# Token embedding, gated scan mixer and block-quantised linear layer with residuals

A Trainium2 kernel in raw Bass, and a series of changes to it. Each change is traced through the code, then its result is given.

The kernel gathers embedding rows for each sequence, normalises them, projects them, applies a four-tap convolution, a tanh gate and a decay scan, then projects back, normalises again, rounds to a small block-scaled grid and applies a linear layer. Work is software-pipelined: step s runs the main part of sequence s, the second normalisation and quantisation of s - 1, the linear layer and store of s - 2, and prepares s + 1. A lead-in step, two unrolled steps, a hardware loop of four steps per trip and a few unrolled last steps cover all sequences. Five engine programs run side by side; matmul operands are split into a high and a low part, and PSUM is divided into `psT`, `psU`, `psZ` and `psO`, two banks each. Only semaphores order the engines, and the waited counts are computed from the step number.

## The inputs

The reference program's inputs, by name, type and shape:

~~~text
x: int32 [32, 512]
L0_tok_weight: float32 [50257, 256]
L0_tok_keep_mask: float32 [50257, 1]
L0_attn_in_proj_w: float32 [768, 256]
L0_attn_conv_w: float32 [512, 1, 4]
L0_attn_conv_b: float32 [512]
L0_attn_x_proj_w: float32 [128, 512]
L0_attn_dt_proj_w: float32 [512, 512]
L0_attn_dt_proj_b: float32 [512]
L0_attn_A_log: float32 [512, 64]
L0_attn_D: float32 [512]
L0_attn_out_proj_w: float32 [256, 512]
L0_ffn_weight: float32 [256, 256]
L0_ffn_bias: float32 [256]
~~~

## The kernel

This version passes the check below.

~~~python
from contextlib import ExitStack
import math
import concourse.bass as bass
from concourse import mybir
F32 = mybir.dt.float32
F32R = mybir.dt.float32r
F8 = mybir.dt.float8e4
I32 = mybir.dt.int32
ALU = mybir.AluOpType
ACT = mybir.ActivationFunctionType
AX = mybir.AxisListType
P = 128
LN_EPS = 1e-5
DECAY = 0.9
BLOCK = 32
FP6_MAX = 7.5
SCALE_FLOOR = 1e-30
OUT_SCALE = 0.25 * 0.1
TO_F8 = 2.0 ** -6
NUDGE = 2.0 ** -20
def lm_tower_kernel(nc, x, table, in_wT, conv_w, conv_b, dt_wT, dt_b, out_wT, ffn_w, ffn_b, out):
    NSEQ, _, C = x.shape
    T = C * P
    D = table.shape[1] - 1
    DI = dt_wT.shape[0]
    TAPS = conv_w.shape[2]
    M = DI // P
    KD = D // P
    NB = D // BLOCK
    RING = 4
    assert T == 512 and KD == 2 and M == 4 and C == 4 and TAPS == 4 and NSEQ % RING == 0
    out_rows = out.rearrange("s (c p) d -> s p c d", p=P)
    with ExitStack() as ctx:
        def sb(name, shape, dt=F32):
            return ctx.enter_context(nc.sbuf_tensor(name, shape, dt))
        def psum(name, shape):
            return ctx.enter_context(nc.psum_tensor(name, shape, F32))
        def sem(name):
            return ctx.enter_context(nc.semaphore(name))
        in_hi, in_lo = sb("in_hi", [P, KD, DI + D], F32R), sb("in_lo", [P, KD, DI + D], F32R)
        dt_hi, dt_lo = sb("dt_hi", [P, M, DI], F32R), sb("dt_lo", [P, M, DI], F32R)
        ow_hi, ow_lo = sb("ow_hi", [P, M, D], F32R), sb("ow_lo", [P, M, D], F32R)
        ffn_hi, ffn_lo = sb("ffn_hi", [P, KD, D], F32R), sb("ffn_lo", [P, KD, D], F32R)
        bias = sb("bias", [P, D])
        cw = sb("cw", [P, M, TAPS])
        cb = sb("cb", [P, M])
        dtb = sb("dtb", [P, M])
        gate_b = sb("gate_b", [P, M])
        ident = sb("ident", [P, P])
        decay = sb("decay", [P, T])
        neg_half = sb("neg_half", [P, C])
        ids = sb("ids", [P, 2, C], I32)
        rows = sb("rows", [P, RING, C, D + 1])
        h = rows[:, :, :, 0:D]
        n1 = sb("n1", [P, C, D])
        nT_hi, nT_lo = sb("nT_hi", [P, 2, KD, T], F32R), sb("nT_lo", [P, 2, KD, T], F32R)
        u = sb("u", [P, M, T])
        u_hi, u_lo = sb("u_hi", [P, M, T], F32R), sb("u_lo", [P, M, T], F32R)
        g = sb("g", [P, M, T])
        y = sb("y", [P, M, T])
        y_hi, y_lo = sb("y_hi", [P, M, T], F32R), sb("y_lo", [P, M, T], F32R)
        h2 = sb("h2", [P, 2, C, D])
        n2 = sb("n2", [P, C, D])
        q8 = sb("q8", [P, C * NB, BLOCK], F8)
        xd = sb("xd", [P, C, D])
        xT_hi, xT_lo = sb("xT_hi", [P, KD, T], F32R), sb("xT_lo", [P, KD, T], F32R)
        stats1, stats2 = sb("stats1", [P, C, 6]), sb("stats2", [P, C, 6])
        mv1, mv2 = sb("mv1", [P, C, 2]), sb("mv2", [P, C, 2])
        ve1, ve2 = sb("ve1", [P, C]), sb("ve2", [P, C])
        rstd1, rstd2 = sb("rstd1", [P, C]), sb("rstd2", [P, C])
        nmr1, nmr2 = sb("nmr1", [P, C]), sb("nmr2", [P, C])
        amax, bscale, brecip = sb("amax", [P, C * NB]), sb("bscale", [P, C * NB]), sb("brecip", [P, C * NB])
        in_stage = g[:].rearrange("p m t -> p (m t)")[:, 0:KD * (DI + D)].rearrange("p (k o) -> p k o", k=KD)
        dt_stage = y
        ow_stage = sb("ow_stage", [P, M, D])
        fw = h2[:, 0, 0:KD, :]
        fv = h2[:, 0, KD:2 * KD, :]
        fq_near = h2[:, 1, 0:KD, :]
        fq_low = h2[:, 1, KD:2 * KD, :]
        fmid = n2[:, 0:KD, :]
        fabove = n2[:, KD:2 * KD, :]
        fd = xd[:, 0:KD, :]
        psT = psum("psT", [P, KD, T])
        psU = psum("psU", [P, 2, T])
        psZ = psum("psZ", [P, 2, T])
        psO = psum("psO", [P, C, D])
        psO_tiles = psO[:].rearrange("p (b c) d -> p b (c d)", b=2)
        psZ_chunks = psZ[:].rearrange("p b (c d) -> p (b c) d", d=D)
        in_loaded, dt_loaded, ow_loaded, small_loaded, ffn_loaded, bias_loaded = (
            sem(n) for n in ("in_loaded", "dt_loaded", "ow_loaded", "small_loaded", "ffn_loaded", "bias_loaded"))
        zeroed, ident_ready, const_ready = sem("zeroed"), sem("ident_ready"), sem("const_ready")
        in_hi_ready, in_lo_ready = sem("in_hi_ready"), sem("in_lo_ready")
        dt_hi_ready, dt_lo_ready = sem("dt_hi_ready"), sem("dt_lo_ready")
        ow_hi_ready, ow_lo_ready = sem("ow_hi_ready"), sem("ow_lo_ready")
        gate_b_ready = sem("gate_b_ready")
        ffn_step, ffn_t_psum, ffn_hi_ready, ffn_lo_ready = (
            sem(n) for n in ("ffn_step", "ffn_t_psum", "ffn_hi_ready", "ffn_lo_ready"))
        ids_loaded = [sem(f"ids_loaded{b}") for b in range(2)]
        gathered = [sem(f"gathered{b}") for b in range(RING)]
        stored = [sem(f"stored{b}") for b in range(2)]
        GATHERS = C * 16
        h_ready, bn1_done, aggr1_done, var1_ready, rstd1_ready, nmr1_ready, n1_ready, t1_psum = (
            sem(n) for n in ("h_ready", "bn1_done", "aggr1_done", "var1_ready", "rstd1_ready", "nmr1_ready",
                             "n1_ready", "t1_psum"))
        h_chunk, n1_chunk = sem("h_chunk"), sem("n1_chunk")
        nT_hi_ready, nT_lo_ready = sem("nT_hi_ready"), sem("nT_lo_ready")
        u_psum = [sem(f"u_psum{m}") for m in range(M)]
        tap3_done = [sem(f"tap3_done{m}") for m in range(M)]
        tap2_done = [sem(f"tap2_done{m}") for m in range(M)]
        tap1_done = [sem(f"tap1_done{m}") for m in range(M)]
        u_ready = [sem(f"u_ready{m}") for m in range(M)]
        u_hi_ready = [sem(f"u_hi_ready{m}") for m in range(M)]
        u_lo_ready = [sem(f"u_lo_ready{m}") for m in range(M)]
        z_psum = [sem(f"z_psum{m}") for m in range(M)]
        tanh_ready = [sem(f"tanh_ready{m}") for m in range(M)]
        gated = [sem(f"gated{m}") for m in range(M)]
        y_ready = [sem(f"y_ready{m}") for m in range(M)]
        y_hi_ready = [sem(f"y_hi_ready{m}") for m in range(M)]
        y_lo_ready = [sem(f"y_lo_ready{m}") for m in range(M)]
        o_psum = [sem(f"o_psum{b}") for b in range(2)]
        h2_ready = [sem(f"h2_ready{b}") for b in range(2)]
        bn2_done, aggr2_done, var2_ready, rstd2_ready, nmr2_ready, n2_ready = (
            sem(n) for n in ("bn2_done", "aggr2_done", "var2_ready", "rstd2_ready", "nmr2_ready", "n2_ready"))
        amax_ready, bscale_ready, brecip_ready, q_ready, xd_ready, t2_psum = (
            sem(n) for n in ("amax_ready", "bscale_ready", "brecip_ready", "q_ready", "xd_ready", "t2_psum"))
        xT_hi_ready, xT_lo_ready = sem("xT_hi_ready"), sem("xT_lo_ready")
        bias_added, f_psum, result_ready = sem("bias_added"), sem("f_psum"), sem("result_ready")
        def f32(ap):
            return ap.bitcast(F32)
        def later(v):
            return not isinstance(v, int) or v > 0
        class Step:
            def __init__(self, s, r, turn):
                self.s, self.r, self.turn = s, r % RING, turn
                self.b, self.nb = r % 2, (r + 1) % 2
                known = isinstance(s, int)
                self.main = not known or 0 <= s < NSEQ
                self.back = not known or 0 <= s - 1 < NSEQ
                self.tail = not known or 0 <= s - 2 < NSEQ
                self.front = not known or s + 1 < NSEQ
                self.gather = not known or 0 <= s and s + 2 < NSEQ
                self.first = known and s == 0
                self.second = known and s == 1
                self.back_parts = (0, 1) if known and s - 1 == NSEQ - 1 else (None,)
                self.tail_parts = (0, 1) if known and s - 2 == NSEQ - 1 else (None,)
            def ring(self, k):
                return (self.r + k) % RING, self.turn + (self.r + k) // RING + 1
            def pair(self, k):
                return 2 * self.turn + (self.r + k) // 2 + 1
        def span(part):
            return slice(0, C) if part is None else slice(part * C // 2, (part + 1) * C // 2)
        def token_span(part):
            return slice(span(part).start * P, span(part).stop * P)
        def block_span(part):
            return slice(span(part).start * NB, span(part).stop * NB)
        def linear_psum(st):
            return psO if st.main else psZ_chunks
        def xd_psum(part):
            return psU if part == 1 else psT
        def u_psum_tile(st, m):
            return psO_tiles[:, m - 2, :] if st.first and m >= 2 else psU[:, m % 2, :]
        lead_in = Step(-1, -1 % RING, -1)
        def steps(eng, step):
            first = 2
            for s in range(0, first):
                step(Step(s, s % RING, s // RING))
            turns = (NSEQ - first - 2) // RING
            with eng.Fori(0, turns) as turn:
                for r in range(first, first + RING):
                    step(Step(RING * turn + r, r, turn + r // RING))
            for s in range(first + RING * turns, NSEQ + 2):
                step(Step(s, s % RING, s // RING))
        block = ctx.enter_context(nc.Block())
        @block.sync
        def _(sp):
            sp.dma_start(ids[:, 0, :], x[0]).then_inc(ids_loaded[0], 16)
            sp.dma_start(in_stage, in_wT.rearrange("(k p) o -> p k o", p=P)).then_inc(in_loaded, 16)
            sp.dma_start(ids[:, 1, :], x[1]).then_inc(ids_loaded[1], 16)
            sp.dma_start(fw, ffn_w.rearrange("(t p) k -> p t k", p=P)).then_inc(ffn_loaded, 16)
            sp.wait_ge(gathered[0], GATHERS)
            sp.dma_start(dt_stage[:], dt_wT.rearrange("(k p) o -> p k o", p=P)).then_inc(dt_loaded, 16)
            sp.dma_start(ow_stage[:], out_wT.rearrange("(k p) o -> p k o", p=P)).then_inc(ow_loaded, 16)
            sp.dma_start(cw[:], conv_w).then_inc(small_loaded, 16)
            sp.dma_start(cb[:], conv_b).then_inc(small_loaded, 16)
            sp.dma_start(dtb[:], dt_b).then_inc(small_loaded, 16)
            sp.dma_start(bias[:], ffn_b.partition_broadcast(P)).then_inc(bias_loaded, 16)
            def step(st):
                s = st.s
                if st.gather:
                    ring, turn = st.ring(0)
                    sp.wait_ge(gathered[ring], GATHERS * turn)
                    sp.dma_start(ids[:, st.b, :], x[s + 2]).then_inc(ids_loaded[st.b], 16)
                if st.tail:
                    for part in st.tail_parts:
                        sp.wait_ge(result_ready, s - 1 + (part or 0))
                        sp.dma_start(out_rows[s - 2][:, span(part)],
                                     h2[:, st.b, span(part)]).then_inc(stored[st.b], 16)
            steps(sp, step)
            sp.wait_ge(stored[0], 16 * (NSEQ // 2))
            sp.wait_ge(stored[1], 16 * (NSEQ // 2 + 1))
        @block.gpsimd
        def _(pool):
            pool.memset(ident[:], 0.0).then_inc(zeroed, 1)
            pool.memset(decay[:], DECAY).then_inc(const_ready, 1)
            pool.memset(neg_half[:], -0.5).then_inc(const_ready, 1)
            pool.wait_ge(zeroed, 1)
            pool.affine_select(out=ident[:], in_=ident[:], compare_op=ALU.not_equal, fill=1.0, base=0,
                               pattern=[[-1, P]], channel_multiplier=1).then_inc(ident_ready, 1)
            def gather(b, ring):
                for c in range(C):
                    at = bass.IndirectOffsetOnAxis(ap=ids[:, b, c:c + 1], axis=0)
                    pool.indirect_dma_start(out=rows[:, ring, c, :], out_offset=None, in_=table,
                                            in_offset=at).then_inc(gathered[ring], 16)
            for n in range(2):
                pool.wait_ge(ids_loaded[n], 16)
                gather(n, n)
            pool.wait_ge(const_ready, 2)
            def step(st):
                s = st.s
                def split_y(m, s):
                    pool.wait_ge(y_hi_ready[m], s + 1)
                    if m == 0 and later(s):
                        pool.wait_ge(o_psum[1], s)
                    pool.tensor_tensor(y_lo[:, m, :], y[:, m, :], f32(y_hi[:, m, :]),
                                       ALU.subtract).then_inc(y_lo_ready[m], 1)
                def split_u(m):
                    pool.wait_ge(u_hi_ready[m], s + 1)
                    if m == 0 and later(s):
                        pool.wait_ge(z_psum[M - 1], s)
                    pool.tensor_tensor(u_lo[:, m, :], u[:, m, :], f32(u_hi[:, m, :]),
                                       ALU.subtract).then_inc(u_lo_ready[m], 1)
                if st.back:
                    split_y(M - 1, s - 1)
                if st.main:
                    split_u(0)
                    split_u(1)
                if st.tail:
                    for part in st.tail_parts:
                        pool.wait_ge(n2_ready, s - 1 + (part or 0))
                        cs = h2[:, st.b, span(part)]
                        pool.tensor_tensor(cs, cs, bias[:].unsqueeze(1).to_broadcast([P, cs.shape[1], D]),
                                           ALU.add).then_inc(bias_added, 1)
                if st.main:
                    split_u(2)
                    split_u(3)
                if st.gather:
                    pool.wait_ge(ids_loaded[st.b], 16 * st.pair(2))
                    if later(s - 1):
                        pool.wait_ge(h2_ready[1], s - 1)
                if st.back:
                    for part in st.back_parts:
                        cs = span(part)
                        pool.wait_ge(var2_ready, s + (part or 0))
                        pool.tensor_tensor(rstd2[:, cs], ve2[:, cs], neg_half[:, cs],
                                           ALU.pow).then_inc(rstd2_ready, 1)
                if st.front:
                    pool.wait_ge(var1_ready, s + 2)
                    pool.tensor_tensor(rstd1[:], ve1[:], neg_half[:], ALU.pow).then_inc(rstd1_ready, 1)
                if st.gather:
                    gather(st.b, st.ring(2)[0])
                if st.main:
                    for m in range(M - 1):
                        split_y(m, s)
            step(lead_in)
            pool.wait_ge(dt_hi_ready, 1)
            pool.tensor_tensor(dt_lo[:], dt_stage[:], f32(dt_hi[:]), ALU.subtract).then_inc(dt_lo_ready, 1)
            pool.wait_ge(bias_loaded, 16)
            steps(pool, step)
        @block.scalar
        def _(act):
            act.wait_ge(in_loaded, 16)
            act.activation(in_hi[:], in_stage, ACT.Copy).then_inc(in_hi_ready, 1)
            def dt_proj_hi():
                act.wait_ge(dt_loaded, 16)
                act.activation(dt_hi[:], dt_stage[:], ACT.Copy).then_inc(dt_hi_ready, 1)
            def out_proj_hi():
                act.wait_ge(ow_loaded, 16)
                act.activation(ow_hi[:], ow_stage[:], ACT.Copy, scale=OUT_SCALE).then_inc(ow_hi_ready, 1)
            def linear_hi():
                act.wait_ge(ffn_t_psum, 1)
                act.activation(ffn_hi[:], psT[:, :, 0:D], ACT.Copy).then_inc(ffn_hi_ready, 1)
            def step(st):
                s, nb = st.s, st.nb
                def first_tap(m):
                    act.wait_ge(u_psum[m], s + 1)
                    if later(s):
                        act.wait_ge(gated[m], s)
                    act.activation(u[:, m, :], u_psum_tile(st, m), ACT.Identity, bias=cb[:, m:m + 1],
                                   scale=cw[:, m, TAPS - 1:TAPS]).then_inc(tap3_done[m], 1)
                def split_u(m):
                    act.wait_ge(u_ready[m], s + 1)
                    if m == 0 and later(s):
                        act.wait_ge(z_psum[M - 1], s)
                    act.activation(u_hi[:, m, :], u[:, m, :], ACT.Copy).then_inc(u_hi_ready[m], 1)
                def tanh(m):
                    act.wait_ge(z_psum[m], s + 1)
                    if later(s):
                        act.wait_ge(y_ready[m], s)
                    act.activation(g[:, m, :], psZ[:, m % 2, :], ACT.Tanh, bias=gate_b[:, m:m + 1],
                                   scale=0.5).then_inc(tanh_ready[m], 1)
                def split_y(m, s=s):
                    act.wait_ge(y_ready[m], s + 1)
                    if m == 0 and later(s):
                        act.wait_ge(o_psum[1], s)
                    act.activation(y_hi[:, m, :], y[:, m, :], ACT.Copy).then_inc(y_hi_ready[m], 1)
                def mask_rows():
                    ring, turn = st.ring(1)
                    act.wait_ge(gathered[ring], GATHERS * turn)
                    for c in range(C):
                        ins = act.activation(h[:, ring, c, :], h[:, ring, c, :], ACT.Copy,
                                             scale=rows[:, ring, c, D:D + 1])
                        if st is lead_in and c < C - 1:
                            ins.then_inc(h_chunk, 1)
                    ins.then_inc(h_ready, 1)
                def normalise1():
                    ring = st.ring(1)[0]
                    act.wait_ge(nmr1_ready, s + 2)
                    if later(s + 1):
                        act.wait_ge(t1_psum, s + 1)
                    for c in range(C):
                        ins = act.activation(n1[:, c, :], h[:, ring, c, :], ACT.Identity, bias=nmr1[:, c:c + 1],
                                             scale=rstd1[:, c:c + 1])
                        if st is lead_in and c < C - 1:
                            ins.then_inc(n1_chunk, 1)
                    ins.then_inc(n1_ready, 1)
                def normalise2(part):
                    act.wait_ge(nmr2_ready, s + (part or 0))
                    if later(s - 1):
                        act.wait_ge(q_ready, s - 1)
                    for c in range(C)[span(part)]:
                        ins = act.activation(n2[:, c, :], h2[:, nb, c, :], ACT.Identity, bias=nmr2[:, c:c + 1],
                                             scale=rstd2[:, c:c + 1])
                    ins.then_inc(n2_ready, 1)
                if st.main:
                    first_tap(0)
                if st.back:
                    split_y(M - 1, s - 1)
                if st.main:
                    first_tap(1)
                if st.tail:
                    for part in st.tail_parts:
                        act.wait_ge(t2_psum, s - 1 + (part or 0))
                        t = token_span(part)
                        act.activation(xT_hi[:, :, t], xd_psum(part)[:, :, t], ACT.Copy).then_inc(xT_hi_ready, 1)
                if st.second:
                    linear_hi()
                if st.first:
                    first_tap(2)
                    first_tap(3)
                if st.main:
                    split_u(0)
                    split_u(1)
                if st.main and not st.first:
                    first_tap(2)
                    first_tap(3)
                if st.front:
                    mask_rows()
                if st.main:
                    split_u(2)
                    split_u(3)
                    tanh(0)
                if st.back:
                    for part in st.back_parts:
                        normalise2(part)
                if st.main:
                    tanh(1)
                    split_y(0)
                if st.front:
                    normalise1()
                if st is lead_in:
                    dt_proj_hi()
                if st.main:
                    split_y(1)
                    tanh(2)
                if st.front:
                    act.wait_ge(t1_psum, s + 2)
                    if later(s):
                        act.wait_ge(o_psum[1], s)
                    act.activation(nT_hi[:, nb], psT[:], ACT.Copy).then_inc(nT_hi_ready, 1)
                if st.main:
                    tanh(3)
                    split_y(2)
            step(lead_in)
            out_proj_hi()
            act.wait_ge(small_loaded, 48)
            act.wait_ge(in_lo_ready, 1)
            act.wait_ge(gate_b_ready, 1)
            steps(act, step)
        @block.vector
        def _(dve):
            def blocks(ap):
                return ap.rearrange("p c (b k) -> p (c b) k", k=BLOCK)
            def spread(ap):
                return ap.unsqueeze(2).to_broadcast([P, ap.shape[1], BLOCK])
            dve.wait_ge(in_hi_ready, 1)
            dve.tensor_tensor(in_lo[:], in_stage, f32(in_hi[:]), ALU.subtract).then_inc(in_lo_ready, 1)
            def out_proj_lo():
                dve.wait_ge(ow_hi_ready, 1)
                dve.scalar_tensor_tensor(ow_lo[:], ow_stage[:], OUT_SCALE, f32(ow_hi[:]), ALU.mult,
                                         ALU.subtract).then_inc(ow_lo_ready, 1)
            nw = KD * NB
            def weight_neighbours():
                dve.wait_ge(ffn_loaded, 16)
                dve.tensor_reduce(amax[:, 0:nw], blocks(fw), AX.X, ALU.max,
                                  apply_absolute_value=True).then_inc(ffn_step, 1)
                dve.wait_ge(ffn_step, 1)
                dve.tensor_scalar(bscale[:, 0:nw], amax[:, 0:nw], 1.0 / FP6_MAX, SCALE_FLOOR, ALU.mult,
                                  ALU.max).then_inc(ffn_step, 1)
                dve.wait_ge(ffn_step, 2)
                dve.reciprocal(brecip[:, 0:nw], bscale[:, 0:nw]).then_inc(ffn_step, 1)
                dve.wait_ge(ffn_step, 3)
                dve.scalar_tensor_tensor(blocks(fv), blocks(fw), TO_F8, spread(brecip[:, 0:nw]), ALU.mult,
                                         ALU.mult).then_inc(ffn_step, 1)
                dve.wait_ge(ffn_step, 4)
                dve.tensor_copy(q8[:, 0:nw, :], blocks(fv), saturate=False).then_inc(ffn_step, 1)
                dve.tensor_scalar(q8[:, nw:2 * nw, :], blocks(fv), -NUDGE * TO_F8, None, ALU.add,
                                  saturate=False).then_inc(ffn_step, 1)
                dve.wait_ge(ffn_step, 5)
                dve.tensor_copy(blocks(fq_near), q8[:, 0:nw, :]).then_inc(ffn_step, 1)
                dve.wait_ge(ffn_step, 6)
                dve.tensor_copy(blocks(fq_low), q8[:, nw:2 * nw, :]).then_inc(ffn_step, 1)
            def compare_weight():
                dve.wait_ge(ffn_step, 8)
                dve.tensor_tensor(fmid, fq_near, fq_low, ALU.add).then_inc(ffn_step, 1)
                dve.tensor_tensor(fd, fq_near, fq_low, ALU.subtract).then_inc(ffn_step, 1)
                dve.wait_ge(ffn_step, 9)
                dve.scalar_tensor_tensor(fabove, fv, 2.0, fmid, ALU.mult, ALU.is_gt).then_inc(ffn_step, 1)
            def choose_weight():
                dve.wait_ge(ffn_step, 11)
                dve.tensor_tensor(fd, fd, fabove, ALU.mult).then_inc(ffn_step, 1)
                dve.wait_ge(ffn_step, 12)
                dve.tensor_tensor(fq_low, fq_low, fd, ALU.add).then_inc(ffn_step, 1)
                dve.wait_ge(ffn_step, 13)
                dve.scalar_tensor_tensor(blocks(fw), blocks(fq_low), 1.0 / TO_F8, spread(bscale[:, 0:nw]),
                                         ALU.mult, ALU.mult).then_inc(ffn_step, 1)
            def linear_lo():
                dve.wait_ge(ffn_hi_ready, 1)
                dve.tensor_tensor(ffn_lo[:], psT[:, :, 0:D], f32(ffn_hi[:]), ALU.subtract).then_inc(ffn_lo_ready, 1)
            def step(st):
                s, nb = st.s, st.nb
                def convolve(*order):
                    done = (tap3_done, tap2_done, tap1_done, u_ready)
                    for i, m in enumerate(order):
                        back = 1 + order[:i].count(m)
                        dve.wait_ge(done[back - 1][m], s + 1)
                        dve.scalar_tensor_tensor(u[:, m, back:T], u_psum_tile(st, m)[:, 0:T - back],
                                                 cw[:, m, TAPS - 1 - back:TAPS - back], u[:, m, back:T],
                                                 ALU.mult, ALU.add).then_inc(done[back][m], 1)
                def add_h(half):
                    dve.wait_ge(o_psum[half], s)
                    cs = slice(half * C // 2, (half + 1) * C // 2)
                    dve.tensor_tensor(h2[:, nb, cs, :], h[:, st.ring(-1)[0], cs, :], psO[:, cs, :],
                                      ALU.add).then_inc(h2_ready[half], 1)
                    dve.wait_ge(h2_ready[half], s)
                    for c in range(half * C // 2, (half + 1) * C // 2):
                        ins = dve.bn_stats(stats2[:, c, :], h2[:, nb, c, :])
                    if half == 1 or st.back_parts[0] is not None:
                        ins.then_inc(bn2_done, 1)
                def variance2(part):
                    dve.wait_ge(const_ready, 2)
                    dve.wait_ge(bn2_done, s + (part or 0))
                    for c in range(C)[span(part)]:
                        ins = dve.bn_aggr(mv2[:, c, :], stats2[:, c, :])
                    ins.then_inc(aggr2_done, 1)
                    dve.wait_ge(aggr2_done, s + (part or 0))
                    dve.tensor_scalar(ve2[:, span(part)], mv2[:, span(part), 1], LN_EPS, None,
                                      ALU.add).then_inc(var2_ready, 1)
                def mean_term2(part):
                    cs = span(part)
                    dve.wait_ge(rstd2_ready, s + (part or 0))
                    dve.scalar_tensor_tensor(nmr2[:, cs], mv2[:, cs, 0], -1.0, rstd2[:, cs], ALU.mult,
                                             ALU.mult).then_inc(nmr2_ready, 1)
                def block_max(part):
                    dve.wait_ge(n2_ready, s + (part or 0))
                    dve.tensor_reduce(amax[:, block_span(part)], blocks(n2[:, span(part)]), AX.X, ALU.max,
                                      apply_absolute_value=True).then_inc(amax_ready, 1)
                def block_scale(part):
                    bs = block_span(part)
                    dve.wait_ge(amax_ready, s + (part or 0))
                    dve.tensor_scalar(bscale[:, bs], amax[:, bs], 1.0 / FP6_MAX, SCALE_FLOOR, ALU.mult,
                                      ALU.max).then_inc(bscale_ready, 1)
                def inverse_scale(part):
                    bs = block_span(part)
                    if later(s - 1):
                        dve.wait_ge(t2_psum, s - 1)
                    dve.wait_ge(bscale_ready, s + (part or 0))
                    dve.reciprocal(brecip[:, bs], bscale[:, bs]).then_inc(brecip_ready, 1)
                def round_to_grid(part):
                    bs = block_span(part)
                    dve.wait_ge(const_ready, 2)
                    dve.wait_ge(brecip_ready, s + (part or 0))
                    dve.scalar_tensor_tensor(q8[:, bs], blocks(n2[:, span(part)]), TO_F8, spread(brecip[:, bs]),
                                             ALU.mult, ALU.mult, saturate=False).then_inc(q_ready, 1)
                def dequantise(part):
                    bs = block_span(part)
                    dve.wait_ge(const_ready, 2)
                    dve.wait_ge(q_ready, s + (part or 0))
                    dve.scalar_tensor_tensor(blocks(xd[:, span(part)]), q8[:, bs], 1.0 / TO_F8,
                                             spread(bscale[:, bs]), ALU.mult, ALU.mult).then_inc(xd_ready, 1)
                def split_xT(part):
                    t = token_span(part)
                    dve.wait_ge(xT_hi_ready, s - 1 + (part or 0))
                    dve.tensor_tensor(xT_lo[:, :, t], xd_psum(part)[:, :, t], f32(xT_hi[:, :, t]),
                                      ALU.subtract).then_inc(xT_lo_ready, 1)
                def add_linear(part):
                    cs = span(part)
                    dve.wait_ge(bias_added, s - 1 + (part or 0))
                    dve.wait_ge(f_psum, s - 1 + (part or 0))
                    dve.tensor_tensor(h2[:, st.b, cs], h2[:, st.b, cs], linear_psum(st)[:, cs, :],
                                      ALU.add).then_inc(result_ready, 1)
                def gate(m):
                    dve.wait_ge(tanh_ready[m], s + 1)
                    dve.scalar_tensor_tensor(g[:, m, :], g[:, m, :], 3.0, u[:, m, :], ALU.add,
                                             ALU.mult).then_inc(gated[m], 1)
                def scan(m):
                    dve.wait_ge(gated[m], s + 1)
                    if later(s):
                        dve.wait_ge(y_lo_ready[m], s)
                    dve.tensor_tensor_scan(y[:, m, :], decay[:], g[:, m, :], 0.0, ALU.mult,
                                           ALU.add).then_inc(y_ready[m], 1)
                if not st.main and st is not lead_in:
                    if st.back:
                        split_xT(None)
                        add_h(0)
                        variance2(0)
                        mean_term2(0)
                        add_h(1)
                        variance2(1)
                        block_max(0)
                        mean_term2(1)
                        block_scale(0)
                        inverse_scale(0)
                        round_to_grid(0)
                        dequantise(0)
                        block_max(1)
                        block_scale(1)
                        inverse_scale(1)
                        round_to_grid(1)
                        dequantise(1)
                        add_linear(None)
                    else:
                        split_xT(0)
                        split_xT(1)
                        add_linear(0)
                        add_linear(1)
                    return
                if st.main:
                    convolve(0, 1, 0, 1, 0, 1)
                if st.back:
                    add_h(0)
                if st.main:
                    convolve(2, 2, 3, 2, 3, 3)
                if st.back:
                    add_h(1)
                    variance2(None)
                if st.tail:
                    split_xT(None)
                if st.second:
                    linear_lo()
                if st.back:
                    mean_term2(None)
                if st.front:
                    if st is not lead_in:
                        dve.wait_ge(h_ready, s + 2)
                    for c in range(C):
                        if st is lead_in and c < C - 1:
                            dve.wait_ge(h_chunk, c + 1)
                        elif st is lead_in:
                            dve.wait_ge(h_ready, 1)
                        ins = dve.bn_stats(stats1[:, c, :], h[:, st.ring(1)[0], c, :])
                    ins.then_inc(bn1_done, 1)
                if st.main:
                    gate(0)
                if st.front:
                    dve.wait_ge(const_ready, 2)
                    dve.wait_ge(bn1_done, s + 2)
                    for c in range(C):
                        ins = dve.bn_aggr(mv1[:, c, :], stats1[:, c, :])
                    ins.then_inc(aggr1_done, 1)
                    dve.wait_ge(aggr1_done, s + 2)
                    dve.tensor_scalar(ve1[:], mv1[:, :, 1], LN_EPS, None, ALU.add).then_inc(var1_ready, 1)
                if st.main:
                    scan(0)
                if st.back:
                    block_max(None)
                if st.front:
                    dve.wait_ge(rstd1_ready, s + 2)
                    dve.scalar_tensor_tensor(nmr1[:], mv1[:, :, 0], -1.0, rstd1[:], ALU.mult,
                                             ALU.mult).then_inc(nmr1_ready, 1)
                if st is lead_in:
                    weight_neighbours()
                    compare_weight()
                if st.back:
                    block_scale(None)
                if st.main:
                    gate(1)
                if st.back:
                    inverse_scale(None)
                if st.main:
                    scan(1)
                if st.first:
                    choose_weight()
                if st.tail:
                    add_linear(None)
                if st.back:
                    round_to_grid(None)
                if st.back and not st.front:
                    dequantise(None)
                if st.main:
                    gate(2)
                if st.front:
                    dve.wait_ge(nT_hi_ready, s + 2)
                    if later(s):
                        dve.wait_ge(o_psum[1], s)
                    dve.tensor_tensor(nT_lo[:, nb], psT[:], f32(nT_hi[:, nb]), ALU.subtract).then_inc(nT_lo_ready, 1)
                if st.main:
                    scan(2)
                if st.back and st.front:
                    dequantise(None)
                if st.main:
                    gate(3)
                    if st.tail:
                        dve.wait_ge(stored[st.b], 16 * st.pair(-2))
                    scan(3)
            step(lead_in)
            dve.wait_ge(small_loaded, 48)
            dve.tensor_scalar(gate_b[:], dtb[:], 0.5, -0.5 * math.log(2.0), ALU.mult, ALU.add).then_inc(gate_b_ready, 1)
            out_proj_lo()
            dve.wait_ge(dt_lo_ready, 1)
            steps(dve, step)
        @block.tensor
        def _(pe):
            pe.wait_ge(ident_ready, 1)
            def transpose_weight():
                pe.wait_ge(ffn_step, 14)
                pe.wait_ge(nT_lo_ready, 2)
                for t in range(KD):
                    for k in range(KD):
                        ins = pe.transpose(psT[:, k, t * P:(t + 1) * P], fw[:, t, k * P:(k + 1) * P], ident[:])
                ins.then_inc(ffn_t_psum, 1)
            def step(st):
                s, b, nb = st.s, st.b, st.nb
                def in_proj(m):
                    if m == 0:
                        pe.wait_ge(nT_hi_ready, s + 1)
                    if m >= 2:
                        if not st.first:
                            pe.wait_ge(u_ready[m - 2], s + 1)
                    elif later(s):
                        pe.wait_ge(u_ready[m + 2], s)
                    o = slice(m * P, (m + 1) * P)
                    tile = u_psum_tile(st, m)
                    for k in range(KD):
                        pe.matmul(tile, in_hi[:, k, o], nT_hi[:, b, k, :], start=(k == 0), stop=False)
                        pe.matmul(tile, in_lo[:, k, o], nT_hi[:, b, k, :], start=False, stop=False)
                        if m == 0 and k == 0:
                            pe.wait_ge(nT_lo_ready, s + 1)
                        ins = pe.matmul(tile, in_hi[:, k, o], nT_lo[:, b, k, :], start=False,
                                        stop=(k == KD - 1))
                    ins.then_inc(u_psum[m], 1)
                def out_proj(half):
                    if half == 0 and later(s - 2):
                        pe.wait_ge(xd_ready, s - 1)
                    chunks = range(C)[span(half)]
                    r = slice(DI, DI + D)
                    for c in chunks:
                        t = slice(c * P, (c + 1) * P)
                        for k in range(KD):
                            pe.matmul(psO[:, c, :], nT_hi[:, nb, k, t], in_hi[:, k, r],
                                      start=(k == 0 and c == chunks[0]), stop=False)
                            pe.matmul(psO[:, c, :], nT_hi[:, nb, k, t], in_lo[:, k, r], start=False, stop=False)
                            pe.matmul(psO[:, c, :], nT_lo[:, nb, k, t], in_hi[:, k, r], start=False, stop=False)
                        for k in range(M - 1):
                            if c == 0:
                                pe.wait_ge(y_hi_ready[k], s)
                                pe.wait_ge(y_lo_ready[k], s)
                            pe.matmul(psO[:, c, :], y_hi[:, k, t], ow_hi[:, k, :], start=False, stop=False)
                            pe.matmul(psO[:, c, :], y_hi[:, k, t], ow_lo[:, k, :], start=False, stop=False)
                            pe.matmul(psO[:, c, :], y_lo[:, k, t], ow_hi[:, k, :], start=False, stop=False)
                    k = M - 1
                    if half == 0:
                        pe.wait_ge(y_hi_ready[k], s)
                        pe.wait_ge(y_lo_ready[k], s)
                    for c in chunks:
                        t = slice(c * P, (c + 1) * P)
                        pe.matmul(psO[:, c, :], y_hi[:, k, t], ow_hi[:, k, :], start=False, stop=False)
                        pe.matmul(psO[:, c, :], y_hi[:, k, t], ow_lo[:, k, :], start=False, stop=False)
                        ins = pe.matmul(psO[:, c, :], y_lo[:, k, t], ow_hi[:, k, :], start=False,
                                        stop=(c == chunks[-1]))
                    ins.then_inc(o_psum[half], 1)
                def dt_proj(m):
                    if m >= 2:
                        pe.wait_ge(tanh_ready[m - 2], s + 1)
                    elif later(s):
                        pe.wait_ge(tanh_ready[m + 2], s)
                    o = slice(m * P, (m + 1) * P)
                    for k in range(M):
                        if st.first and m == 0 and k == 0:
                            pe.wait_ge(dt_lo_ready, 1)
                        if m == 0:
                            pe.wait_ge(u_hi_ready[k], s + 1)
                        pe.matmul(psZ[:, m % 2, :], dt_hi[:, k, o], u_hi[:, k, :], start=(k == 0), stop=False)
                        pe.matmul(psZ[:, m % 2, :], dt_lo[:, k, o], u_hi[:, k, :], start=False, stop=False)
                        if m == 0:
                            pe.wait_ge(u_lo_ready[k], s + 1)
                        ins = pe.matmul(psZ[:, m % 2, :], dt_hi[:, k, o], u_lo[:, k, :], start=False,
                                        stop=(k == M - 1))
                    ins.then_inc(z_psum[m], 1)
                def linear(part):
                    to = linear_psum(st)
                    pe.wait_ge(xT_hi_ready, s - 1 + (part or 0))
                    pe.wait_ge(xT_lo_ready, s - 1 + (part or 0))
                    if st.main and st.back:
                        pe.wait_ge(h2_ready[1], s)
                    for c in range(C)[span(part)]:
                        t = slice(c * P, (c + 1) * P)
                        for k in range(KD):
                            pe.matmul(to[:, c, :], xT_hi[:, k, t], ffn_hi[:, k, :], start=(k == 0), stop=False)
                            pe.matmul(to[:, c, :], xT_hi[:, k, t], ffn_lo[:, k, :], start=False, stop=False)
                            ins = pe.matmul(to[:, c, :], xT_lo[:, k, t], ffn_hi[:, k, :], start=False,
                                            stop=(k == KD - 1))
                    ins.then_inc(f_psum, 1)
                def to_channels(src, to, done, part=None):
                    for c in range(C)[span(part)]:
                        if st is lead_in and c < C - 1:
                            pe.wait_ge(n1_chunk, c + 1)
                        elif st is lead_in:
                            pe.wait_ge(n1_ready, 1)
                        for k in range(KD):
                            ins = pe.transpose(to[:, k, c * P:(c + 1) * P], src[:, c, k * P:(k + 1) * P], ident[:])
                    ins.then_inc(done, 1)
                def transpose_xd(part):
                    pe.wait_ge(xd_ready, s - 1 + (part or 0))
                    if st.main:
                        pe.wait_ge(nT_lo_ready, s + 1)
                    elif part is not None:
                        pe.wait_ge(xT_lo_ready, s - 2)
                    to_channels(xd, xd_psum(part), t2_psum, part)
                if st.main:
                    in_proj(0)
                    in_proj(1)
                if st.tail:
                    for part in st.tail_parts:
                        transpose_xd(part)
                if st.second:
                    transpose_weight()
                if st.back:
                    out_proj(0)
                if st.main:
                    in_proj(2)
                    in_proj(3)
                if st.back:
                    out_proj(1)
                if st.main:
                    dt_proj(0)
                    dt_proj(1)
                if st.tail:
                    for part in st.tail_parts:
                        linear(part)
                if st.main:
                    dt_proj(2)
                if st.front:
                    if st is not lead_in:
                        pe.wait_ge(n1_ready, s + 2)
                    if st.second:
                        pe.wait_ge(ffn_lo_ready, 1)
                    if later(s - 1):
                        pe.wait_ge(xT_lo_ready, s - 1)
                    to_channels(n1, psT, t1_psum)
                if st.main:
                    dt_proj(3)
                if st.first:
                    pe.wait_ge(ow_lo_ready, 1)
            step(lead_in)
            pe.wait_ge(in_lo_ready, 1)
            steps(pe, step)
def kernel(**inputs):
    import numpy as np
    import concourse.bacc as bacc
    from concourse.bass_utils import run_bass_kernel_spmd
    nc = bacc.Bacc("TRN2", target_bir_lowering=False, num_devices=1)
    ids = np.asarray(inputs["x"])
    n_seq, n_tok = ids.shape
    def by_partition(a):
        a = np.asarray(a)
        return a.reshape(-1, P, *a.shape[1:]).swapaxes(0, 1)
    laid = {
        "x": ids.reshape(n_seq, n_tok // P, P).transpose(0, 2, 1),
        "table": np.concatenate([inputs["L0_tok_weight"], inputs["L0_tok_keep_mask"]], axis=1),
        "in_wT": np.asarray(inputs["L0_attn_in_proj_w"]).T,
        "conv_w": by_partition(np.asarray(inputs["L0_attn_conv_w"])[:, 0, :]),
        "conv_b": by_partition(inputs["L0_attn_conv_b"]),
        "dt_wT": np.asarray(inputs["L0_attn_dt_proj_w"]).T,
        "dt_b": by_partition(inputs["L0_attn_dt_proj_b"]),
        "out_wT": np.asarray(inputs["L0_attn_out_proj_w"]).T,
        "ffn_w": np.asarray(inputs["L0_ffn_weight"]),
        "ffn_b": np.asarray(inputs["L0_ffn_bias"]),
    }
    arrays, args = {}, []
    for name, a in laid.items():
        a = np.ascontiguousarray(a)
        arrays[name] = a
        args.append(nc.dram_tensor(name, a.shape, mybir.dt.from_np(a.dtype), kind="ExternalInput").ap())
    d_model = laid["ffn_w"].shape[0]
    args.append(nc.dram_tensor("out", (n_seq, n_tok, d_model), F32, kind="ExternalOutput").ap())
    lm_tower_kernel(nc, *args)
    r = run_bass_kernel_spmd(nc, [arrays], core_ids=[0])
    return r.results[0]["out"]
~~~

## The check

Each version is built for the chip and then run in the instruction-level simulator with its race detector on. The run must end, and the outputs must be finite and agree with the reference within bounds. A version can fail by a data race (a PSUM bank conflict among them), a semaphore race, a deadlock, NaN or inf, wrong values, a read of memory that it has not written, or a refusal by the build. The simulator fills memory that was never written with NaN and refuses most reads of bytes that still belong to an earlier tile.

## Change 1, to the kernel above

~~~diff
--- before.py
+++ after.py
@@ -688,24 +688,29 @@
                         ins = pe.matmul(psO[:, c, :], y_lo[:, k, t], ow_hi[:, k, :], start=False,
                                         stop=(c == chunks[-1]))
                     ins.then_inc(o_psum[half], 1)
-                def dt_proj(m):
-                    if m >= 2:
-                        pe.wait_ge(tanh_ready[m - 2], s + 1)
-                    elif later(s):
-                        pe.wait_ge(tanh_ready[m + 2], s)
-                    o = slice(m * P, (m + 1) * P)
+                def dt_proj(*tiles):
+                    for m in tiles:
+                        if m >= 2:
+                            pe.wait_ge(tanh_ready[m - 2], s + 1)
+                        elif later(s):
+                            pe.wait_ge(tanh_ready[m + 2], s)
+                    if st.first and 0 in tiles:
+                        pe.wait_ge(dt_lo_ready, 1)
                     for k in range(M):
-                        if st.first and m == 0 and k == 0:
-                            pe.wait_ge(dt_lo_ready, 1)
-                        if m == 0:
+                        if 0 in tiles:
                             pe.wait_ge(u_hi_ready[k], s + 1)
-                        pe.matmul(psZ[:, m % 2, :], dt_hi[:, k, o], u_hi[:, k, :], start=(k == 0), stop=False)
-                        pe.matmul(psZ[:, m % 2, :], dt_lo[:, k, o], u_hi[:, k, :], start=False, stop=False)
-                        if m == 0:
+                        for m in tiles:
+                            o = slice(m * P, (m + 1) * P)
+                            pe.matmul(psZ[:, m % 2, :], dt_hi[:, k, o], u_hi[:, k, :], start=(k == 0), stop=False)
+                            pe.matmul(psZ[:, m % 2, :], dt_lo[:, k, o], u_hi[:, k, :], start=False, stop=False)
+                        if 0 in tiles:
                             pe.wait_ge(u_lo_ready[k], s + 1)
-                        ins = pe.matmul(psZ[:, m % 2, :], dt_hi[:, k, o], u_lo[:, k, :], start=False,
-                                        stop=(k == M - 1))
-                    ins.then_inc(z_psum[m], 1)
+                        for m in tiles:
+                            o = slice(m * P, (m + 1) * P)
+                            ins = pe.matmul(psZ[:, m % 2, :], dt_hi[:, k, o], u_lo[:, k, :], start=False,
+                                            stop=(k == M - 1))
+                            if k == M - 1:
+                                ins.then_inc(z_psum[m], 1)
                 def linear(part):
                     to = linear_psum(st)
                     pe.wait_ge(xT_hi_ready, s - 1 + (part or 0))
@@ -751,7 +756,9 @@
                     in_proj(3)
                 if st.back:
                     out_proj(1)
-                if st.main:
+                if st.first:
+                    dt_proj(0, 1)
+                elif st.main:
                     dt_proj(0)
                     dt_proj(1)
                 if st.tail:
~~~

This change lets `dt_proj` take several tiles and, in the first step, runs tiles 0 and 1 together, alternating their matmuls over `k`. Two things are to be checked: whether the accumulation groups of `psZ[:, 0]` and `psZ[:, 1]` can be open together without disturbing each other, and whether every matmul still follows the waits for its `u_hi`, `u_lo` and `psZ` tiles.

`psZ` is `[P, 2, T]` in fp32 with `T == 512`, so each half takes 512 × 4 = 2048 bytes per partition, exactly one bank. The Trainium skill ("PSUM — Partial Sum Buffer") states that a matmul opening a group clears written-bits only in the bank it writes. `start=(k == 0)` on each tile's first matmul therefore clears that tile's bits alone, and its eleven later matmuls carry `start=False` and add. The two groups can be open together.

In the first step `dt_lo_ready` is waited for ahead of the loop, and the subtract behind it had itself waited for `dt_hi_ready`. At each `k`, `u_hi_ready[k]` at 1 precedes the four matmuls on `u_hi`, and `u_lo_ready[k]` at 1 precedes the two on `u_lo`. `psZ` has no earlier user, and the `split_u` calls need no `z_psum` in this step. Each `z_psum[m]` rises once, at `k == M - 1`, on its tile's last matmul. In other steps `dt_proj(0)` waits for all four `k`, and the remaining tiles keep their `tanh_ready` waits.

Verdict: it passes the check.

Result: the version passed the check.

## Change 2, on top of change 1

~~~diff
--- before.py
+++ after.py
@@ -154,7 +154,7 @@
         def block_span(part):
             return slice(span(part).start * NB, span(part).stop * NB)
         def linear_psum(st):
-            return psO if st.main else psZ_chunks
+            return psZ_chunks if st.back and not st.main else psO
         def xd_psum(part):
             return psU if part == 1 else psT
         def u_psum_tile(st, m):
@@ -331,17 +331,21 @@
                         ins = act.activation(n2[:, c, :], h2[:, nb, c, :], ACT.Identity, bias=nmr2[:, c:c + 1],
                                              scale=rstd2[:, c:c + 1])
                     ins.then_inc(n2_ready, 1)
-                if st.main:
-                    first_tap(0)
-                if st.back:
-                    split_y(M - 1, s - 1)
-                if st.main:
-                    first_tap(1)
-                if st.tail:
+                def split_xT():
                     for part in st.tail_parts:
                         act.wait_ge(t2_psum, s - 1 + (part or 0))
                         t = token_span(part)
                         act.activation(xT_hi[:, :, t], xd_psum(part)[:, :, t], ACT.Copy).then_inc(xT_hi_ready, 1)
+                if st.main:
+                    first_tap(0)
+                if st.tail and not st.main:
+                    split_xT()
+                if st.back:
+                    split_y(M - 1, s - 1)
+                if st.main:
+                    first_tap(1)
+                if st.tail and st.main:
+                    split_xT()
                 if st.second:
                     linear_hi()
                 if st.first:
@@ -367,8 +371,6 @@
                     split_y(0)
                 if st.front:
                     normalise1()
-                if st is lead_in:
-                    dt_proj_hi()
                 if st.main:
                     split_y(1)
                     tanh(2)
@@ -381,6 +383,7 @@
                     tanh(3)
                     split_y(2)
             step(lead_in)
+            dt_proj_hi()
             out_proj_hi()
             act.wait_ge(small_loaded, 48)
             act.wait_ge(in_lo_ready, 1)
@@ -497,7 +500,7 @@
                     dve.wait_ge(q_ready, s + (part or 0))
                     dve.scalar_tensor_tensor(blocks(xd[:, span(part)]), q8[:, bs], 1.0 / TO_F8,
                                              spread(bscale[:, bs]), ALU.mult, ALU.mult).then_inc(xd_ready, 1)
-                def split_xT(part):
+                def split_xT(part, s=s):
                     t = token_span(part)
                     dve.wait_ge(xT_hi_ready, s - 1 + (part or 0))
                     dve.tensor_tensor(xT_lo[:, :, t], xd_psum(part)[:, :, t], f32(xT_hi[:, :, t]),
@@ -536,16 +539,16 @@
                         block_scale(1)
                         inverse_scale(1)
                         round_to_grid(1)
+                        split_xT(0, s + 1)
                         dequantise(1)
                         add_linear(None)
                     else:
-                        split_xT(0)
                         split_xT(1)
                         add_linear(0)
                         add_linear(1)
                     return
                 if st.main:
-                    convolve(0, 1, 0, 1, 0, 1)
+                    convolve(*(0, 0, 0, 1, 1, 1) if st.first else (0, 1, 0, 1, 0, 1))
                 if st.back:
                     add_h(0)
                 if st.main:
@@ -589,7 +592,6 @@
                                              ALU.mult).then_inc(nmr1_ready, 1)
                 if st is lead_in:
                     weight_neighbours()
-                    compare_weight()
                 if st.back:
                     block_scale(None)
                 if st.main:
@@ -625,6 +627,7 @@
             step(lead_in)
             dve.wait_ge(small_loaded, 48)
             dve.tensor_scalar(gate_b[:], dtb[:], 0.5, -0.5 * math.log(2.0), ALU.mult, ALU.add).then_inc(gate_b_ready, 1)
+            compare_weight()
             out_proj_lo()
             dve.wait_ge(dt_lo_ready, 1)
             steps(dve, step)
~~~

This change moves the final steps' `split_xT` work earlier, puts the last step's linear output in `psO`, reorders the first `convolve`, and moves `dt_proj_hi` and `compare_weight` past the lead-in. Two things are to be checked: whether the wait in `split_xT(0, s + 1)` can be met before `dequantise(1)` runs, and whether `add_h` has finished reading `psO` before the last `linear(0)` writes it.

At `s = NSEQ` the early call waits for `xT_hi_ready` at NSEQ. Tail steps 2 to NSEQ give NSEQ - 1, so the last step's part 0 copy supplies it. That copy needs `t2_psum` at NSEQ from `transpose_xd(0)`, which needs `xd_ready` at NSEQ and `xT_lo_ready` at NSEQ - 1. `dequantise(0)` and `split_xT(None)` supply these, both ahead on the vector queue. The scalar engine's two `normalise2` calls need the two `mean_term2` calls, also ahead, and `q_ready` at NSEQ - 1 from the step before. `dequantise(1)` is not in the chain. `linear(None)`, the last reader of the old `xT_lo`, stands ahead of `transpose_xd(0)` on the tensor queue, so the early subtract follows its reads.

`linear_psum` gives `psZ_chunks` at NSEQ and `psO` at NSEQ + 1. The last `linear(0)` waits for `xT_lo_ready` at NSEQ, supplied by the early subtract. That subtract stands behind `dve.wait_ge(h2_ready[half], s)` for both halves, so both adds that read `psO` have finished.

`compare_weight` still carries `ffn_step` from 8 to 11 ahead of `choose_weight`, `dt_proj_hi` still waits only for `dt_loaded`, and each reordered tap keeps its `done[back - 1][m]` wait.

Verdict: it passes the check.

Result: the version passed the check.

## Change 3, on top of change 2

~~~diff
--- before.py
+++ after.py
@@ -154,7 +154,7 @@
         def block_span(part):
             return slice(span(part).start * NB, span(part).stop * NB)
         def linear_psum(st):
-            return psZ_chunks if st.back and not st.main else psO
+            return psO if st.main else psZ_chunks
         def xd_psum(part):
             return psU if part == 1 else psT
         def u_psum_tile(st, m):
~~~

This change makes `linear_psum` return `psZ_chunks` in both tail steps that have no main part, where the last of them used `psO`. Two things are to be checked: whether `add_linear(None)` has finished reading `psZ_chunks` before the last step's `linear(0)` writes it, and whether `linear` and `add_linear` pick the same buffer in every step.

At `s = NSEQ`, `linear(None)` writes all four chunks of `psZ_chunks`, and `add_linear(None)`, the step's last vector instruction, reads them. At `s = NSEQ + 1`, `linear(0)` writes chunks 0 and 1, the bank of `psZ[:, 0]`. Ahead of that write the tensor engine waits for `xd_ready` at NSEQ and NSEQ + 1, and for `xT_hi_ready` and `xT_lo_ready` at NSEQ.

On the vector engine, `split_xT(0, s + 1)` supplies `xT_lo_ready` at NSEQ and `dequantise(1)` supplies `xd_ready` at NSEQ + 1. Both stand before `add_linear(None)`, the second directly before it. No wait on the tensor engine covers the add, so a matmul can write the bank while the vector engine reads it. The Trainium skill ("PSUM — Partial Sum Buffer") states that the hardware does not arbitrate such a pair and raises an error.

`linear` and `add_linear` both call `linear_psum(st)`, which depends on `st.main` alone, so they agree in every step. The race is between two successive steps that share one buffer.

Verdict: it fails with a data race.

Result: the version failed with a data race.

~~~text
PsumBankConflict: PSUM bank conflict (core 0): PE WRITE(psZ) and the earlier DVE READ(psZ) both use PSUM bank 4, partitions 0-31, and nothing orders them: the earlier instruction is DVE instruction #1624 and engine PE is only synchronized with DVE instructions through #1623. Two engines may not access one 2048-byte PSUM bank within the same 32-partition quadrant at the same time, reads included and whether or not their bytes overlap (here partitions 0-127 on DVE and 0-127 on PE): the bank is one single-ported RAM per partition and the hardware does not arbitrate. On trn2 the NEFF runs to completion and NRT reports TRAINIUM_NC_ERROR_TYPE_PSUM_COLLISION (NRT_EXEC_COMPLETED_WITH_ERR, code 1004), a colliding read can return corrupted data and a colliding Activation or DVE write is mostly dropped; measured for every pairing of a PE write, an Activation read or write and a DVE read or write in one block, clean across quadrants and across banks. Order the two with a semaphore wait, or put them on different banks. (neuron-cc's scheduler fences such pairs, in a pass concourse does not run; Tile serializes the accesses to each PSUM bank.)
[cut]
~~~

## Change 4, on top of change 2

~~~diff
--- before.py
+++ after.py
@@ -548,7 +548,7 @@
                         add_linear(1)
                     return
                 if st.main:
-                    convolve(*(0, 0, 0, 1, 1, 1) if st.first else (0, 1, 0, 1, 0, 1))
+                    convolve(0, 1, 0, 1, 0, 1)
                 if st.back:
                     add_h(0)
                 if st.main:
@@ -592,6 +592,7 @@
                                              ALU.mult).then_inc(nmr1_ready, 1)
                 if st is lead_in:
                     weight_neighbours()
+                    compare_weight()
                 if st.back:
                     block_scale(None)
                 if st.main:
~~~

This change returns `convolve` to the alternating order in the first step and calls `compare_weight()` in the lead-in step, leaving the call after `gate_b` in place. Two things are to be checked: whether `ffn_step` reaches the 14 that `transpose_weight` waits for only after `choose_weight` has written `fw`, and whether each alternating tap waits for the previous tap on its tile of `u`.

`weight_neighbours` brings `ffn_step` to 8, the lead-in `compare_weight` to 11 and the call after `gate_b` to 14, all before `choose_weight` runs. The 14 no longer stands for a written `fw`. `choose_weight`'s own waits for 12 and 13 are met early too, so its add reads `fd` without waiting for the multiply that writes it, a second fault.

An earlier break is met first, since the second `compare_weight` is issued ahead of the step loop. Its first instruction waits for `ffn_step` at 8 and writes `fmid`, which is `n2[:, 0:KD]`. The third instruction of the first call reads `fmid`. The highest count waited for so far is 9, which covers vector instructions only through the first write of `fmid`; `nT_hi_ready` and `small_loaded` do not cover that read. The write races with it. A chip would rewrite the same sums, so this overlap alone would do no harm there.

The alternating taps each wait for `done[back - 1][m]` at `s + 1`, so the taps on each tile of `u` stay in order.

Verdict: it fails with a data race.

Result: the version failed with a data race.

~~~text
RaceCondition: Single-core race (core 0)
WRITE(n2) without proper synchronization with prior op READ(n2) which is DVE instruction #22, but this WRITE is only synchronized with DVE instructions through #20.
Prior Instruction I-1097 : DVE TensorScalarPtr wait:S[ffn_step]>=9 out=[dt.float32@n2_set+512:[[1024, 128], [1, 512]]] in=[dt.float32@h2_set+512:[[2048, 128], [1, 512]], 2, dt.float32@n2_set:[[1024, 128], [1, 512]]] op0=AluOpType.mult reverse0=False op1=AluOpType.is_gt reverse1=False apply_transpose=False is_tensor_scalar_addr=False is_scalar_tensor_tensor=True is_tensor_tensor_scan=False negate_second_output=False  update:S[ffn_step]++1
[cut]
~~~

## Change 5, on top of change 2

~~~diff
--- before.py
+++ after.py
@@ -500,7 +500,7 @@
                     dve.wait_ge(q_ready, s + (part or 0))
                     dve.scalar_tensor_tensor(blocks(xd[:, span(part)]), q8[:, bs], 1.0 / TO_F8,
                                              spread(bscale[:, bs]), ALU.mult, ALU.mult).then_inc(xd_ready, 1)
-                def split_xT(part, s=s):
+                def split_xT(part):
                     t = token_span(part)
                     dve.wait_ge(xT_hi_ready, s - 1 + (part or 0))
                     dve.tensor_tensor(xT_lo[:, :, t], xd_psum(part)[:, :, t], f32(xT_hi[:, :, t]),
@@ -539,7 +539,6 @@
                         block_scale(1)
                         inverse_scale(1)
                         round_to_grid(1)
-                        split_xT(0, s + 1)
                         dequantise(1)
                         add_linear(None)
                     else:
~~~

This change drops the `s` parameter of the vector engine's `split_xT` and removes the call `split_xT(0, s + 1)` ahead of `dequantise(1)`. Two things are to be checked: whether `xT_lo_ready` reaches the count that `linear(1)` waits for, and whether the first half of `xT_lo` holds the last sequence's values when `linear(0)` reads it.

`split_xT(None)` runs once in each tail step from 2 to NSEQ, which brings `xT_lo_ready` to NSEQ - 1. In step NSEQ + 1 the vector branch makes one `split_xT` call, `split_xT(1)`, which brings it to NSEQ. `linear(0)` waits for `s - 1` = NSEQ and passes. `linear(1)` waits for NSEQ + 1, and no instruction is left to supply that increment.

The stop then spreads. `f_psum` stays at NSEQ, because its last increment belongs to `linear(1)`. `add_linear(1)` waits for `f_psum` at NSEQ + 1, so `result_ready` stays at NSEQ. The sync engine waits for `result_ready` at NSEQ + 1 before its last store. All three are parked for good: a deadlock.

The first half of `xT_lo` was last written by `split_xT(None)` in step NSEQ, for sequence NSEQ - 2. `linear(0)` reads it for sequence NSEQ - 1, with a low part that belongs to another sequence. That is a second fault, in values only; the run never ends, so no output is compared.

Verdict: it deadlocks.

Result: the version deadlocked.

~~~text
DeadlockException: Deadlock detected!
simulate(): machine quiescent with 30 timeline(s) still parked — deadlock:
  core 0 I-155: parked on SemWait { wait: SyncWait { sync_type: semaphore, id: 212, ant_name: Some("result_ready"), wait_mode: sem_ge_imm, wait_value: Some(33), wait_reg: None }, receive_overhead_ns: 0 }
  core 0 I-1951: parked on SemWait { wait: SyncWait { sync_type: semaphore, id: 211, ant_name: Some("f_psum"), wait_mode: sem_ge_imm, wait_value: Some(33), wait_reg: None }, receive_overhead_ns: 7 }
  core 0 I-3714: parked on DeviceAcquire { device: Engine { engine: PE, component: WAIT_STAGE }, role: OTHER, parts: DeviceParts { mask: 65535, mode: 0 } }
[cut]
~~~
